# A change to a kernel

A Trainium2 kernel in raw Bass. Each change is traced through the code before it is run; then its result is given, and at the end why.

## The kernel

This version passes the check below. Parts that the changes do not touch are left out, as marked.

~~~python
from contextlib import ExitStack
import concourse.bass as bass
from concourse import mybir
F32 = mybir.dt.float32
F32R = mybir.dt.float32r
I32 = mybir.dt.int32
I16 = mybir.dt.int16
F16 = mybir.dt.float16
ALU = mybir.AluOpType
ACT = mybir.ActivationFunctionType
AX = mybir.AxisListType.X
ds = bass.ds
P = 128
EPS = 1e-5
HEADS = 8
def build(nc, x, src, dst, W_l, b_l, W_r, gamma0, beta0, Wq, Wk, Wv, gamma1, beta1, out):
    N, D = x.shape
    E = src.shape[0]
    DH = D // HEADS
    KC = D // P
    WINDOWS = -(-N // P)
    LAST = N - (WINDOWS - 1) * P
    WIDTH = D + HEADS
    G = 2
    GE = G * P
    GROUPS = -(-E // GE)
    U = 8
    H = 2
    ITERS = -(-(GROUPS + WINDOWS - 1) // U)
    STEPS = ITERS * U
    TCH = -(-(STEPS + U) // P)
    TS = TCH * P
    TAIL = (GROUPS + 1) * GE - E
    OUTSIDE = 1 << 14
    PAIRS = WINDOWS // 2
    NB = 4
    FOURS = WINDOWS // NB
    assert WINDOWS * WIDTH < 1 << 15 and N <= OUTSIDE and WINDOWS == 2 * PAIRS + 1 == NB * FOURS + 1 and TS <= 512 and GROUPS <= 512 and D == 512
    src_pad = nc.dram_tensor("src_pad", (GROUPS + 1, GE), I32).ap()
    dst_pad = nc.dram_tensor("dst_pad", (GROUPS + 1, GE), I32).ap()
    h0_d = nc.dram_tensor("h0_d", (WINDOWS * P, 2 * D), F16).ap()
    h1_d = nc.dram_tensor("h1_d", (WINDOWS * P, D), F32).ap()
    x1_d = nc.dram_tensor("x1_d", (WINDOWS * P, D), F32).ap()
    kv_d = nc.dram_tensor("kv_d", (WINDOWS * P, 2 * D), F32).ap()
    def sb(ctx, name, shape, dt=F32):
        return ctx.enter_context(nc.sbuf_tensor(name, shape, dt))
    def pb(ctx, name, shape):
        return ctx.enter_context(nc.psum_tensor(name, shape, F32))
    life = ExitStack()
    def sem(name):
        return life.enter_context(nc.semaphore(name))
    def sems(name, n):
        return [sem(f"{name}{k}") for k in range(n)]
    with life:
        sums = sb(life, "sums", [P, WINDOWS * WIDTH])
        src_t = sb(life, "src_t", [P, TS * G], I32)
        rel_t = sb(life, "rel_t", [P, TS * G])
        col_t = sb(life, "col_t", [1, TS], I16)
        par_t = sb(life, "par_t", [1, TS], I16)
        new_t = sb(life, "new_t", [1, TS], I16)
        zero = sb(life, "zero", [1, D], F32R)
        ident = sb(life, "ident", [P, P])
        ones = sb(life, "ones", [P, P])
        lane = sb(life, "lane", [P, P])
        layer, early = ExitStack(), ExitStack()
        A_bc = sb(layer, "A_bc0", [P, D])
        C_bc = sb(layer, "C_bc0", [P, D])
# ... lines 68 to 75 stand in the diff
        def alone(eng):
            eng.sem_inc(alone_count, 1)
        def window(w, width=D):
            return sums[:, ds(w * WIDTH, width)]
        def nc_block():
            def run(program):
                with nc.Block() as block:
                    program(block)
            return run
        def prepare(w_l16, w_r16, bias, unscale):
            with ExitStack() as ctx:
                w_raw = sums[:, 0:2 * KC * D].rearrange("p (k c d) -> p k c d", k=2, c=KC)
                big = sb(ctx, "big", [P, 2, KC])
                top = sb(ctx, "top", [P, KC])
                base2 = sb(ctx, "base2", [P, KC], I32)
                grow = sb(ctx, "grow", [P, KC])
                diag = sb(ctx, "diag", [P, KC, P])
                b_row = sb(ctx, "b_row", [1, D])
                slot_i = sb(ctx, "slot_i", [1, TS], I16)
                before_g = sb(ctx, "before_g", [P, GROUPS])
                NCH = -(-GROUPS * G // P)
                nat_i, nat_f = (sums[:, 2 * KC * D + k * NCH * P:2 * KC * D + (k + 1) * NCH * P].rearrange("p (c e) -> p c e", e=P) for k in range(2))
                nat_i = nat_i.bitcast(I32)
                fill = sb(ctx, "fill", [1, 2, TAIL], I32)
                first_i = sb(ctx, "first_i", [1, GROUPS], I32)
                first = sb(ctx, "first", [1, GROUPS])
                bound = sb(ctx, "bound", [P, 1])
                part = sb(ctx, "part", [P, 1])
                before = sb(ctx, "before", [P, GROUPS])
                cnt = sb(ctx, "cnt", [P, 1])
                pos = sb(ctx, "pos", [P, 1])
                step = sb(ctx, "step", [P, TS])
                passed = sb(ctx, "passed", [P, TS])
                grp = sb(ctx, "grp", [1, TS])
                grp_c = sb(ctx, "grp_c", [1, TS])
                neg = sb(ctx, "neg", [1, TS])
                win = sb(ctx, "win", [1, TS])
                grp_col = sb(ctx, "grp_col", [P, TCH], I32)
                win_col = sb(ctx, "win_col", [P, TCH])
                eidx = sb(ctx, "eidx", [P, 2, TCH, GE], I32)
                rel = sb(ctx, "rel", [P, TCH, GE])
                inw = sb(ctx, "inw", [P, TCH, GE])
                off = sb(ctx, "off", [P, TCH, GE])
                idf = sb(ctx, "idf", [P, TCH, GE])
                ps_f = pb(ctx, "ps_f", [P, 512])
                ps_b = pb(ctx, "ps_b", [P, 512])
                ps_c = pb(ctx, "ps_c", [P, 512])
                ps_t = [pb(ctx, f"ps_t{k}", [P, 512]) for k in range(2)]
                ps_w = [pb(ctx, f"ps_w{k}", [P, 512]) for k in range(2)]
                ps_g = pb(ctx, "ps_g", [P, 512])
                w_in, b_in, nat_in = sems("w_in0", 2), sem("b_in0"), sem("nat_in")
                w_scaled, w_turned, w_high, w_split, spread, unscaled, grown, freed = (
                    sem(n + "0") for n in ("w_scaled", "w_turned", "w_high", "w_split", "spread", "unscaled", "grown", "freed"))
                ended, summed_g, nat_made = sem("ended"), sem("summed_g"), sem("nat_made")
                w16 = (w_l16, w_r16)
                filled, padded, got_first = sem("filled"), sem("padded"), sem("got_first")
                made, const = sem("made"), sem("const")
# ... lines 133 to 137 left out
                def _(block):
                    @block.sync
                    def _(sp):
# ... lines 141 to 156 left out
                        for c in range(NCH):
                            n = min(P, GROUPS * G - c * P)
# ... lines 159 to 169 left out
                    def _(pool):
                        nc.gpsimd.memset(fill[:, 0, :], 0).then_inc(filled, 1)
                        nc.gpsimd.memset(fill[:, 1, :], WINDOWS * P).then_inc(filled, 1)
                        nc.gpsimd.memset(ident[:, :], 0.0).then_inc(made, 1)
# ... lines 174 to 177 left out
                        nc.gpsimd.iota(step[:, :], pattern=[[1, TS]], base=0, channel_multiplier=0, **exact).then_inc(const, 1)
                        nc.gpsimd.iota(lane[:, :], pattern=[[1, P]], base=0, channel_multiplier=0, **exact).then_inc(const, 1)
                        pool.wait_ge(made, 1)
# ... lines 181 to 190 left out
                    def _(pe):
                        pe.wait_ge(const, 6)
                        pe.wait_ge(first_f, 1)
                        nc.tensor.matmul(ps_f[:, 0:GROUPS], ones[0:1, :], first[0:1, :], start=True, stop=True).then_inc(first_b, 1)
                        pe.wait_ge(counted, 1)
                        nc.tensor.matmul(ps_b[:, 0:TS], ones[0:WINDOWS - 1, :], passed[0:WINDOWS - 1, :],
# ... lines 197 to 204 left out
                        nc.tensor.matmul(ps_g[:, 0:GROUPS], ones[0:WINDOWS - 1, :], before_g[0:WINDOWS - 1, :],
# ... lines 206 to 212 left out
                                last = nc.tensor.transpose(ps_w[n % 2][:, o * P:(o + 1) * P], w_raw[:, k, o, c * P:(c + 1) * P], ident[:, :])
                            last.then_inc(w_turned, 1)
                        pe.wait_ge(spread, KC)
                        for c in range(KC):
                            last = nc.tensor.matmul(ps_f[:, c * P:(c + 1) * P], ones[:, :], diag[:, c, :], start=True, stop=True)
                        last.then_inc(unscaled, 1)
                        pe.wait_ge(b_in, 16)
                        pe.wait_ge(freed, 1)
                        nc.tensor.matmul(ps_b[:, :], ones[0:1, :], b_row[0:1, :], start=True, stop=True).then_inc(unscaled, 1)
                        for n, (table, c) in enumerate((t, c) for t in range(2) for c in range(TCH)):
                            if n < TCH:
                                pe.wait_ge(masked, c + 1)
                            if n >= 2:
                                pe.wait_ge(stored, n - 1)
                            given = (rel, idf)[table][:, c, :]
                            for g in range(G):
                                last = nc.tensor.transpose(ps_t[n % 2][:, g * P:(g + 1) * P],
                                                           given[:, g * P:(g + 1) * P], ident[:, :])
                            last.then_inc(turned, 1)
                        pe.wait_ge(nat_made, 1)
                        for c in range(NCH):
                            n = min(P, GROUPS * G - c * P)
                            pe.wait_ge(stored, 2 * TCH + c - 1)
                            nc.tensor.transpose(ps_t[c % 2][:, 0:n], nat_f[0:n, c, :], ident[0:n, 0:n]).then_inc(turned, 1)
                    @block.vector
                    def _(dve):
                        done = [0]
                        def then(ins):
                            done[0] += 1
                            ins.then_inc(chain, 1)
                            dve.wait_ge(chain, done[0])
                        dve.wait_ge(const, 6)
                        dve.wait_ge(got_first, 16)
                        nc.vector.tensor_copy(first[:, :], first_i[:, :]).then_inc(first_f, 1)
                        dve.wait_ge(first_b, 1)
                        then(nc.vector.tensor_scalar(before[:, :], ps_f[:, 0:GROUPS], bound[:, 0:1], None, ALU.is_lt))
                        then(nc.vector.tensor_reduce(cnt[:, :], before[:, :], AX, ALU.add))
                        then(nc.vector.tensor_tensor(pos[:, :], cnt[:, :], part[:, :], ALU.add))
                        nc.vector.tensor_scalar(passed[:, :], step[:, :], pos[:, 0:1], None, ALU.is_ge).then_inc(counted, 1)
                        dve.wait_ge(summed_b, 1)
                        then(nc.vector.tensor_tensor(grp[:, :], step[0:1, :], ps_b[0:1, 0:TS], ALU.subtract))
                        then(nc.vector.tensor_scalar(neg[:, :], grp[:, :], 0.0, None, ALU.is_lt))
                        then(nc.vector.tensor_tensor(win[:, :], ps_b[0:1, 0:TS], neg[:, :], ALU.subtract))
                        then(nc.vector.tensor_scalar(col_t[:, :], win[:, :], float(WIDTH), None, ALU.mult))
                        nc.vector.tensor_scalar(grp_c[:, :], grp[:, :], 0.0, float(GROUPS), ALU.max, ALU.min).then_inc(table_row, 1)
                        then(nc.vector.tensor_copy(win_t[:, :], win[:, :]))
                        then(nc.vector.tensor_scalar(par_t[:, :], win_t[:, :], 1, None, ALU.bitwise_and))
                        then(nc.vector.tensor_scalar(par_t[:, :], par_t[:, :], float(D), None, ALU.mult))
                        then(nc.vector.memset(zero[:, :].bitcast(F32), 0.0))
                        then(nc.vector.memset(new_t[:, 0:1], 1))
                        then(nc.vector.tensor_tensor(new_t[:, 1:TS], win[:, 1:TS], win[:, 0:TS - 1], ALU.not_equal))
                        dve.wait_ge(cols_ps, 1)
                        then(nc.vector.tensor_copy(grp_col[:, :], ps_c[:, 0:2 * TCH:2]))
                        then(nc.vector.tensor_scalar(win_col[:, :], ps_c[:, 2 * TCH:4 * TCH:2], float(P), None, ALU.mult))
                        dve.sem_inc(cols_sb, 1)
                        nc.vector.tensor_scalar(before_g[:, :], step[:, 0:GROUPS], 1.0, cnt[:, 0:1], ALU.add, ALU.is_ge).then_inc(ended, 1)
                        for k in range(3):
# ... lines 270 to 278 stand in the diff
                        for k in range(2):
                            dve.wait_ge(w_in[k], 16)
                            then(nc.vector.tensor_reduce(big[:, k, :], w_raw[:, k, :, :], AX, ALU.max, apply_absolute_value=True))
                        then(nc.vector.tensor_tensor(top[:, :], big[:, 0, :], big[:, 1, :], ALU.max))
                        then(nc.vector.tensor_scalar(top[:, :], top[:, :], 2.0 ** -100, None, ALU.max))
                        then(nc.vector.tensor_scalar(base2[:, :], top[:, :].bitcast(I32), 0x7F800000, None, ALU.bitwise_and))
                        then(nc.vector.reciprocal(grow[:, :], base2[:, :].bitcast(F32)))
                        then(nc.vector.tensor_scalar(grow[:, :], grow[:, :], 1024.0, None, ALU.mult))
                        dve.sem_inc(grown, 1)
                        for c in range(KC):
                            nc.vector.tensor_scalar(diag[:, c, :], ident[:, :], base2[:, c:c + 1].bitcast(F32), None, ALU.mult).then_inc(spread, 1)
                        for n in range(2 * KC):
                            dve.wait_ge(w_high, n + 1)
                            nc.vector.tensor_tensor(w16[n // KC][:, 1, n % KC, :], ps_w[n % 2][:, :], w16[n // KC][:, 0, n % KC, :],
                                                    ALU.subtract).then_inc(w_split, 1)
                        dve.sem_inc(freed, 1)
                        dve.wait_ge(unscaled, 2)
                        then(nc.vector.tensor_scalar(unscale[:, :], ps_f[:, 0:D], 2.0 ** -5, None, ALU.mult))
                        then(nc.vector.reciprocal(bias[:, :], unscale[:, :]))
                        then(nc.vector.tensor_tensor(bias[:, :], bias[:, :], ps_b[:, 0:D], ALU.mult))
                        dve.wait_ge(nat_in, 16 * NCH)
                        n = GROUPS * G - (NCH - 1) * P
                        nc.vector.tensor_copy(nat_f[:, 0:NCH - 1, :], nat_i[:, 0:NCH - 1, :])
                        nc.vector.tensor_copy(nat_f[0:n, NCH - 1, :], nat_i[0:n, NCH - 1, :]).then_inc(nat_made, 1)
                        dve.wait_ge(rows_got, 16 * 2 * TCH)
                        for c in range(TCH):
                            then(nc.vector.tensor_scalar(rel[:, c, :], eidx[:, 1, c, :], win_col[:, c:c + 1], None, ALU.subtract))
                            then(nc.vector.tensor_scalar(inw[:, c, :], rel[:, c, :], 0.0, None, ALU.is_ge))
                            then(nc.vector.scalar_tensor_tensor(off[:, c, :], rel[:, c, :], float(P), inw[:, c, :],
                                                                ALU.is_lt, ALU.mult))
                            then(nc.vector.tensor_scalar(inw[:, c, :], off[:, c, :], -float(OUTSIDE), float(OUTSIDE),
                                                         ALU.mult, ALU.add))
                            nc.vector.tensor_tensor(idf[:, c, :], eidx[:, 0, c, :], inw[:, c, :], ALU.add).then_inc(masked, 1)
                        for n, (table, c) in enumerate((t, c) for t in range(2) for c in range(TCH)):
                            dve.wait_ge(turned, n + 1)
                            to = (rel_t, src_t)[table][:, c * P * G:(c + 1) * P * G]
                            nc.vector.tensor_copy(to.rearrange("p (s g) -> p g s", g=G),
                                                  ps_t[n % 2][:, 0:GE].rearrange("p (g s) -> p g s", g=G)).then_inc(stored, 1)
                        for c in range(NCH):
                            n = min(P, GROUPS * G - c * P)
                            dve.wait_ge(turned, 2 * TCH + c + 1)
                            nc.vector.tensor_copy(nat_t[:, c * P:c * P + n], ps_t[c % 2][:, 0:n]).then_inc(stored, 1)
        def dense(A_bc, C_bc):
            M = 3
            given = (Wq, Wk, Wv)
            with ExitStack() as ctx:
                w_hi = sb(ctx, "w_hi", [P, M, KC, D], F32R)
                w_lo = sb(ctx, "w_lo", [P, M, KC, D], F32R)
                x_sb = sb(ctx, "x_sb", [P, 2, D])
                x1 = sb(ctx, "x1_sb", [P, 2, D])
                h = sb(ctx, "h", [P, 2, D])
                st = sb(ctx, "st", [P, 6])
                mv = sb(ctx, "mv", [P, 2])
                sd = sb(ctx, "sd", [P, 1])
                rs = sb(ctx, "rs", [P, 2])
                nb = sb(ctx, "nb", [P, 2])
                hT_hi = sb(ctx, "hT_hi", [P, 2, D], F32R)
# ... lines 336 to 349 left out
                turned, high, split, made, by_act, by_dve = (
# ... lines 351 to 354 left out
                def q_part(w, part):
                    return slots[:, ds(w * 2 * WIDTH + part * D, D)]
                @nc_block()
                def _(block):
                    @block.sync
                    def _(sp):
                        def load(w, par, n=P):
                            if later(w):
                                sp.wait_ge(t_made, w - 1)
                            sp.dma_start(x_sb[0:n, par, :], x[ds(w * P, n), :]).then_inc(x_in[par], 16)
                        def keep(w, par):
                            sp.wait_ge(h_made, w + 1)
                            sp.dma_start(x1_d[ds(w * P, P), :], x1[:, par, :]).then_inc(kept[par], 16)
                            sp.dma_start(h1_d[ds(w * P, P), :], h[:, par, :]).then_inc(kept[par], 16)
                        def store(w, par):
                            sp.wait_ge(by_act, w + 1)
                            sp.wait_ge(by_dve, w + 1)
                            sp.dma_start(kv_d[ds(w * P, P), :], o_sb[:, par, :, :].rearrange("p a d -> p (a d)")).then_inc(stored[par], 16)
# ... lines 373 to 397 left out
                    def _(pool):
                        def shift(w, i, par):
                            pool.wait_ge(x_in[par], 16 * (i + 1))
                            nc.gpsimd.tensor_tensor(x_sb[:, par, :], x_sb[:, par, :], C_bc[:, :], ALU.add).then_inc(t_sum, 1)
# ... lines 402 to 406 left out
                    def _(dve):
# ... lines 408 to 414 left out
                        nc.vector.tensor_scalar(grow[:, 0, :], norm2, -1.0, float(199 << 23), ALU.mult, ALU.add).then_inc(grown, 1)
                        nc.vector.tensor_scalar(grow[:, 1, :], norm2, float(52 << 23), None, ALU.add).then_inc(grown, 1)
                        dve.wait_ge(grown, 3)
                        for k in range(2):
                            dve.wait_ge(w_in[k], 16)
                            nc.vector.tensor_tensor(w_st[k][:, :, :], w_st[k][:, :, :],
                                                    grow[:, k, :].bitcast(F32).unsqueeze(1).to_broadcast([P, KC, D]),
                                                    ALU.mult).then_inc(w_grown, 1)
# ... lines 423 to 425 left out
                        def statistics(w, i, par):
                            at = w * 6
                            def then(ins, k):
                                ins.then_inc(normal, 1)
                                dve.wait_ge(normal, at + k)
                            if later(w):
                                dve.wait_ge(kept[par], 32 * i)
                            then(nc.vector.tensor_tensor(x1[:, par, :], window(w), A_bc[:, :], ALU.mult), 1)
                            dve.wait_ge(t_sum, w + 1)
                            then(nc.vector.tensor_tensor(x1[:, par, :], x1[:, par, :], x_sb[:, par, :], ALU.add), 2)
# ... lines 436 to 439 left out
                            nc.vector.tensor_scalar(sd[:, :], mv[:, 1:2], EPS, None, ALU.add).then_inc(var_ready, 1)
# ... lines 441 to 444 left out
                            then(nc.vector.scalar_tensor_tensor(nb[:, par:par + 1], mv[:, 0:1], -1.0, rs[:, par:par + 1],
                                                                ALU.mult, ALU.mult), 6)
                            dve.sem_inc(shift_ready, 1)
                        def split_h(w, par):
                            if later(w):
                                dve.wait_ge(made, M * (w - 1))
                            part_low(w, ps_t[par][:, :], hT_lo[:, par, :], hT_hi[:, par, :], high, split)
                        def read(w, i, par):
                            dve.wait_ge(made, M * w + 2)
# ... lines 454 to 477 left out
                    def _(act):
# ... lines 479 to 499 left out
                        def high_h(w, par):
                            act.wait_ge(turned, w + 1)
                            if later(w):
                                act.wait_ge(made, M * (w - 1))
                            nc.scalar.copy(hT_hi[:, par, :], ps_t[par][:, :]).then_inc(high, 1)
                        def read(w, i, par):
                            act.wait_ge(made, M * w + M)
# ... lines 507 to 529 left out
                    def _(pe):
# ... lines 531 to 540 left out
                        def products(w, par):
# ... lines 542 to 545 left out
                            for k in range(M):
# ... lines 547 to 551 left out
                                last.then_inc(made, 1)
# ... lines 553 to 562 left out
        def embed():
            XB = 3
            with ExitStack() as ctx:
# ... lines 566 to 578 left out
                def slot(w, part, n=1):
                    return slots[:, ds(w * 2 * WIDTH + part * D, n * D)]
# ... lines 581 to 583 left out
                def _(block):
                    @block.sync
                    def _(sp):
                        def load(q, buf):
                            if not below(q, XB):
                                sp.wait_ge(h_made, NB * (q - XB + 1))
                            sp.dma_start(x_sb[:, buf, :, :], x[ds(q * NB * P, NB * P), :].rearrange("(b p) d -> p b d", p=P)).then_inc(x_in[buf], 16)
                        def store(w):
                            sp.wait_ge(split, w + 1)
                            sp.dma_start(h0_d[ds(w * P, P), :], slot(w, 0, 2)).then_inc(stored, 16)
# ... lines 594 to 610 left out
                    def _(dve):
# ... lines 612 to 616 left out
                        def variances(q, n):
                            dve.wait_ge(joined, q * NB + n)
                            nc.vector.tensor_scalar(sd[:, 0:n], mv[:, 0:n, 1], EPS, None, ALU.add).then_inc(var_ready, 1)
                        def scales(q, buf, n):
# ... lines 621 to 623 left out
                            nc.vector.scalar_tensor_tensor(nb[:, buf, 0:n], mv[:, 0:n, 0], -1.0, rs[:, buf, 0:n],
                                                           ALU.mult, ALU.mult).then_inc(shift_ready, 1)
# ... lines 626 to 677 left out
        def aggregate(w_l16, w_r16, bias, S1, S2):
            with ExitStack() as ctx:
# ... lines 680 to 705 left out
                def _(block):
                    @block.gpsimd
                    def _(pool):
                        for n in range(GROUPS):
# ... lines 710 to 715 left out
                    def _(sp):
                        LAG = U // 2
                        def pass_on(n, i, u, release=True):
                            sp.wait_ge(rows_in[u], 16 * G * (i + 1))
                            sp.sem_inc(ready, 1)
                            if release:
                                last = sp.value_load(last_t[0:1, ds(n - LAG, 1)], min_val=1, max_val=U + STEPS)
# ... lines 723 to 726 left out
                        with sp.Fori(1, GROUPS // U) as i:
                            for u in range(U):
                                pass_on(i * U + u, i, u)
                        for n in range(GROUPS // U * U, GROUPS):
# ... lines 731 to 750 left out
                    def _(dve):
# ... lines 752 to 757 left out
                        def one_hot(i, u):
                            s = i * U + u
                            dve.wait_ge(ps_made, s + 1)
                            nc.vector.tensor_tensor(hot[:, u, :, :], lane[:, :].unsqueeze(1).to_broadcast([P, G, P]),
                                                    rel_t[:, ds(s * G, G)].unsqueeze(2).to_broadcast([P, G, P]),
                                                    ALU.is_equal).then_inc(hot_made, 1)
                        def degree(w, par):
                            dve.wait_ge(averaged, w + 2)
                            nc.vector.tensor_scalar(rd[:, :], psc[:, ds(par, 1)], 1.0, None, ALU.max).then_inc(counted, 1)
# ... lines 767 to 772 left out
                        def flush(w, n=P):
                            base = w * IN_FLUSH
                            to, kept = sums[:, ds(w * WIDTH, D)], sums[0:n, ds(w * WIDTH, D)]
                            dve.wait_ge(products, w + 2)
                            nc.vector.scalar_tensor_tensor(pre[:, :], ps_z[:, :], 2.0 ** -15, bias[:, :], ALU.mult, ALU.add).then_inc(flushing, 1)
# ... lines 778 to 781 left out
                            nc.vector.tensor_tensor(S1[0:n, :], S1[0:n, :], kept, ALU.add).then_inc(flushing, 1)
                            nc.vector.tensor_tensor(sq[0:n, :], kept, kept, ALU.mult).then_inc(flushing, 1)
                            dve.wait_ge(flushing, base + 4)
                            nc.vector.tensor_tensor(S2[0:n, :], S2[0:n, :], sq[0:n, :], ALU.add).then_inc(flushing, 1)
                        def close_before(s):
                            [new] = load_values(mybir.EngineType.DVE, past_t[0], s, 1, 1)
                            with dve.If(new):
                                w = dve.value_load(back_t[0][0:1, ds(s, 1)], min_val=0, max_val=WINDOWS - 1)
                                [par] = load_values(mybir.EngineType.DVE, par_t, s - 1, 1, D)
# ... lines 791 to 793 left out
                                [second] = load_values(mybir.EngineType.DVE, past_t[1], s, 1, 1)
                                with dve.If(second):
                                    low_parts(dve.value_load(back_t[1][0:1, ds(s, 1)], min_val=0, max_val=WINDOWS - 1))
                                [third] = load_values(mybir.EngineType.DVE, past_t[2], s, 1, 1)
                                with dve.If(third):
                                    flush(dve.value_load(back_t[2][0:1, ds(s, 1)], min_val=0, max_val=WINDOWS - 1))
                        for u in range(U):
                            one_hot(0, u)
                            if u > BEHIND:
                                close_before(u - BEHIND)
                        with dve.Fori(1, ITERS) as i:
                            for u in range(U):
                                one_hot(i, u)
                                close_before(i * U + u - BEHIND)
                        for s in range(STEPS - BEHIND, STEPS):
                            close_before(s)
                        dve.wait_ge(ps_made, U + STEPS)
                        degree(WINDOWS - 1, (WINDOWS - 1) % 2 * D)
                        low_parts(WINDOWS - 2)
                        flush(WINDOWS - 3)
                        low_parts(WINDOWS - 1)
                        flush(WINDOWS - 2)
                        flush(WINDOWS - 1, LAST)
                    @block.tensor
                    def _(pe):
                        pe.sem_inc(ps_made, U)
                        pe.sem_inc(products, 1)
                        pe.wait_ge(const, 2)
                        def turn(w):
                            pe.wait_ge(averaged, w + 3)
                            pe.wait_ge(low, w + 1)
                            for c in range(KC):
                                for part in range(2):
                                    nc.tensor.matmul(ps_h0[:, c * P:(c + 1) * P], slots[:, ds(w * 2 * WIDTH + part * D + c * P, P)], ident16[:, :],
                                                     start=(part == 0), stop=(part == 1))
                            for c in range(KC):
                                last = nc.tensor.transpose(ps_m0[:, c * P:(c + 1) * P], mean[:, c * P:(c + 1) * P], ident[:, :])
                            last.then_inc(turned, 1)
                        def multiply(w):
                            pe.wait_ge(low, w + 2)
                            pe.wait_ge(taken, w + 1)
                            for k, (given, weights) in enumerate(((hT, w_r16), (mT, w_l16))):
                                for c in range(KC):
                                    for part, of in ((0, 0), (0, 1), (1, 0)):
                                        last = nc.tensor.matmul(ps_z[:, :], given[:, part, c * P:(c + 1) * P], weights[:, of, c, :],
                                                                start=(k == c == part == of == 0), stop=(k == 1 and c == KC - 1 and part == 1))
                            last.then_inc(products, 1)
                        def open_window(s, par):
                            [third] = load_values(mybir.EngineType.PE, past_t[2], s, 1, 1)
                            with pe.If(third):
                                multiply(pe.value_load(back_t[2][0:1, ds(s, 1)], min_val=0, max_val=WINDOWS - 1))
                            [second] = load_values(mybir.EngineType.PE, past_t[1], s, 1, 1)
                            with pe.If(second):
                                turn(pe.value_load(back_t[1][0:1, ds(s, 1)], min_val=0, max_val=WINDOWS - 1))
                            w = pe.value_load(win_t[0:1, ds(s, 1)], min_val=0, max_val=WINDOWS - 1)
                            pe.wait_ge(averaged, w + 1)
                            nc.tensor.matmul(pss[:, ds(par, D)], zero[0:1, 0:P], zero[0:1, :], start=True, stop=False, skip_group_check=True)
                            nc.tensor.matmul(psc[:, ds(par, 2)], zero[0:1, 0:P], zero[0:1, 0:2], start=True, stop=False, skip_group_check=True)
# ... lines 852 to 861 stand in the diff
                                pe.wait_ge(ready, need)
                                for g in range(G):
                                    for part in range(2):
                                        nc.tensor.matmul(pss[:, ds(par, D)], hot[:, u, g, :], rows[:, ds(ring + (g * 2 + part) * D, D)],
                                                         start=False, stop=(g == G - 1 and part == 1), skip_group_check=True)
                                    last = nc.tensor.matmul(psc[:, ds(par, 2)], hot[:, u, g, :], ones16[:, :],
                                                            start=False, stop=(g == G - 1), skip_group_check=True)
                                last.then_inc(ps_made, 1)
                        multiply(WINDOWS - 3)
                        turn(WINDOWS - 2)
                        multiply(WINDOWS - 2)
                        turn(WINDOWS - 1)
                        multiply(WINDOWS - 1)
        def load_values(engine, table, s, n, most):
            _, values = nc.values_load_multi_w_load_instructions(
                table[0:1, ds(s, n)], engines=[engine], min_val=0, max_val=most,
                skip_runtime_bounds_check_because="a step's window is one of 0..WINDOWS-1 by how the tables are made")
            return values
        def column_sums(pe, ps, ready, lead, summed):
            def total(w, n=P):
                pe.wait_ge(ready, w + lead + 1)
                nc.tensor.matmul(ps[:, :], ones[0:n, :], window(w)[0:n, :], start=isinstance(w, int) and w == 0,
                                 stop=isinstance(w, int) and w == WINDOWS - 1).then_inc(summed, 1)
            for w in range(NB):
                total(w)
            with pe.Fori(1, FOURS) as i:
                for b in range(NB):
                    total(NB * i + b)
            total(WINDOWS - 1, LAST)
        def share_of(S1, ps):
            nc.vector.tensor_scalar(S1[:, :], ps[:, :], 1.0 / P, None, ALU.mult)
        def batch_norm(tag, before, gamma, beta, after):
            with ExitStack() as ctx:
                A_bc = sb(ctx, "A_bc" + tag, [P, D])
                C_bc = sb(ctx, "C_bc" + tag, [P, D])
                with ExitStack() as inner:
                    S1 = sb(inner, "S1" + tag, [P, D])
                    S2 = sb(inner, "S2" + tag, [P, D])
                    before(S1, S2)
                    coefficients(tag, gamma, beta, S1, S2, A_bc, C_bc)
                after(A_bc, C_bc)
        def coefficients(tag, gamma, beta, S1, S2, A_bc, C_bc, unscale=None):
            with ExitStack() as ctx:
                gb = sb(ctx, "gb" + tag, [1, 2, D])
                mu = sb(ctx, "mu" + tag, [P, D])
                var = sb(ctx, "var" + tag, [P, D])
                ps_s = [pb(ctx, f"ps_s{tag}{k}", [P, 512]) for k in range(4)]
                gb_in, tot, chain, var_ready, dev_ready = (sem(n + tag) for n in ("gb_in", "tot", "cchain", "bn_var", "bn_dev"))
                @nc_block()
                def _(block):
                    @block.sync
                    def _(sp):
                        for k, v in enumerate((gamma, beta)):
                            sp.dma_start(gb[:, k, :], v[:].rearrange("(a n) -> a n", a=1)).then_inc(gb_in, 16)
                    @block.tensor
                    def _(pe):
                        nc.tensor.matmul(ps_s[0][:, :], ones[:, :], S1[:, :], start=True, stop=True).then_inc(tot, 1)
# ... lines 919 to 923 left out
                    def _(dve):
                        done = [0]
                        def then(ins):
                            done[0] += 1
                            ins.then_inc(chain, 1)
                            dve.wait_ge(chain, done[0])
                        dve.wait_ge(tot, 1)
                        then(nc.vector.tensor_scalar(mu[:, :], ps_s[0][:, :], 1.0 / N, None, ALU.mult))
                        then(nc.vector.tensor_tensor(var[:, :], mu[:, :], mu[:, :], ALU.mult))
                        dve.wait_ge(tot, 2)
                        then(nc.vector.scalar_tensor_tensor(var[:, :], ps_s[1][:, :], 1.0 / N, var[:, :], ALU.mult, ALU.subtract))
                        if unscale is not None:
                            then(nc.vector.tensor_tensor(var[:, :], var[:, :], unscale[:, :], ALU.mult))
                            then(nc.vector.tensor_tensor(var[:, :], var[:, :], unscale[:, :], ALU.mult))
                        nc.vector.tensor_scalar(var[:, :], var[:, :], 0.0, EPS, ALU.max, ALU.add).then_inc(var_ready, 1)
# ... lines 939 to 941 left out
                        then(nc.vector.tensor_tensor(A_bc[:, :], ps_s[2][:, :], var[:, :], ALU.mult))
                        if unscale is not None:
                            then(nc.vector.tensor_tensor(A_bc[:, :], A_bc[:, :], unscale[:, :], ALU.mult))
                        then(nc.vector.tensor_tensor(mu[:, :], mu[:, :], A_bc[:, :], ALU.mult))
# ... lines 946 to 950 left out
        def attend():
            HA = 5
            AHEAD = 4
            with ExitStack() as ctx:
# ... lines 955 to 977 left out
                def _(block):
# ... lines 979 to 1032 left out
                    def _(dve):
# ... lines 1034 to 1036 left out
                        def one_hot(s, i, u):
                            dve.wait_ge(ps_made, s + 1)
                            nc.vector.tensor_tensor(hot[:, u, :, :], lane[:, :].unsqueeze(1).to_broadcast([P, G, P]),
                                                    rel_t[:, ds(s * G, G)].unsqueeze(2).to_broadcast([P, G, P]),
                                                    ALU.is_equal).then_inc(hot_made, 1)
                        def multiply(s, i, u):
# ... lines 1043 to 1045 left out
                            nc.vector.tensor_tensor(k, k, ps_q[u % 2][:, :].rearrange("p (g d) -> p g d", g=G), ALU.mult).then_inc(multiplied, 1)
                        def scale(s, i, u):
# ... lines 1048 to 1050 left out
                            nc.vector.tensor_tensor(v, v, w.unsqueeze(3).to_broadcast([P, G, HEADS - HA, DH]), ALU.mult)
# ... lines 1052 to 1054 left out
                        def reduce(s, i, u):
                            dve.wait_ge(multiplied, s + 3)
                            nc.vector.tensor_reduce(score[:, u, :].rearrange("p (g h) -> p g h", g=G),
                                                    kv[:, u, :, 0:D].rearrange("p g (h d) -> p g h d", h=HEADS),
                                                    AX, ALU.add).then_inc(reduced, 1)
# ... lines 1060 to 1062 left out
                        def flush(at, par):
                            nc.vector.tensor_reduce(sums[:, ds(at + D, HEADS)], psc[:, 0:2 * HEADS].rearrange("p (t h) -> p h t", t=2),
                                                    AX, ALU.add)
                            nc.vector.tensor_copy(sums[:, ds(at, D)], pss[:, ds(par, D)])
                        def flush_ended(s, i, u):
                            if not isinstance(s, int) or s:
                                [new] = load_values(mybir.EngineType.DVE, new_t, s, 1, 1)
                                with dve.If(new):
                                    [at] = load_values(mybir.EngineType.DVE, col_t, s - 1, 1, (WINDOWS - 1) * WIDTH)
                                    [par] = load_values(mybir.EngineType.DVE, par_t, s - 1, 1, D)
# ... lines 1073 to 1094 left out
                    def _(pe):
# ... lines 1096 to 1103 left out
                        def expand(s, i, u):
                            [col] = load_values(mybir.EngineType.PE, col_t, s, 1, (WINDOWS - 1) * WIDTH)
                            pe.wait_ge(copied, s + 2)
                            pe.wait_ge(multiplied, s + 1)
                            for g in range(G):
                                for k in range(2):
                                    last = nc.tensor.matmul(ps_q[u % 2][:, g * D:(g + 1) * D], hotT[:, u % 2, g * P:(g + 1) * P],
                                                            slots[:, ds(col * 2 + k * D, D)], start=(k == 0), stop=(k == 1))
                            last.then_inc(expanded, 1)
                        def total(s, i, u):
                            [par] = load_values(mybir.EngineType.PE, par_t, s, 1, D)
                            [new] = load_values(mybir.EngineType.PE, new_t, s, 1, 1)
                            pe.wait_ge(clipped, s + 1)
                            with pe.If(new):
                                nc.tensor.matmul(pss[:, ds(par, D)], zero[0:1, 0:P], zero[0:1, :], start=True, stop=False, skip_group_check=True)
# ... lines 1119 to 1123 left out
                            for g in range(G):
                                nc.tensor.matmul(pss[:, ds(par, D)], hot[:, u, g, :].bitcast(F32), kv[:, u, g, D:2 * D],
# ... lines 1126 to 1138 left out
        def attended(S1, S2):
            with ExitStack() as ctx:
# ... lines 1141 to 1143 left out
                zero2, h_in, inverse, weighted, made, squared, summed1, summed2 = (
# ... lines 1145 to 1147 left out
                def _(block):
                    @block.sync
                    def _(sp):
                        def load(w, b):
                            sp.wait_ge(made, w + 1)
                            sp.dma_start(h1[:, b, :], h1_d[ds(w * P, P), :]).then_inc(h_in[b], 16)
# ... lines 1154 to 1158 left out
                    def _(pool):
                        nc.gpsimd.memset(S2[:, :], 0.0).then_inc(zero2, 1)
                        pool.wait_ge(zero2, 1)
                        def add_square(w, b, n=P):
                            pool.wait_ge(squared, w + 1)
                            nc.gpsimd.tensor_tensor(S2[0:n, :], S2[0:n, :], sq[0:n, b, :], ALU.add).then_inc(summed2, 1)
# ... lines 1165 to 1170 left out
                    def _(pe):
                        column_sums(pe, ps_1, made, NB, summed1)
                    @block.scalar
                    def _(act):
                        def square(w, b):
                            act.wait_ge(made, w + NB + 1)
# ... lines 1177 to 1187 left out
                    def _(dve):
                        dve.sem_inc(made, NB)
                        weights = sums[:, :].rearrange("p (w c) -> p w c", c=WIDTH)[:, :, D:WIDTH]
                        nc.vector.tensor_scalar(weights, weights, 1e-6, None, ALU.add).then_inc(inverse, 1)
# ... lines 1192 to 1194 left out
                        def weight(w):
                            v = window(w).rearrange("p (h d) -> p h d", h=HEADS)
                            z = sums[:, ds(w * WIDTH + D, HEADS)].unsqueeze(2).to_broadcast([P, HEADS, DH])
                            nc.vector.tensor_tensor(v, v, z, ALU.mult).then_inc(weighted, 1)
                        def add_h1(w, i, b):
                            dve.wait_ge(h_in[b], 16 * (i + 1))
                            dve.wait_ge(weighted, w + 1)
                            nc.vector.tensor_tensor(window(w), window(w), h1[:, b, :], ALU.add).then_inc(made, 1)
# ... lines 1203 to 1210 left out
        def finish(A_bc, C_bc):
            with ExitStack() as ctx:
# ... lines 1213 to 1216 left out
                def _(block):
                    @block.sync
                    def _(sp):
                        def load(w, b):
                            sp.wait_ge(done, w + 1)
                            sp.dma_start(x1[:, b, :], x1_d[ds(w * P, P), :]).then_inc(x_in[b], 16)
# ... lines 1223 to 1227 left out
                    def _(act):
                        def store(w, b, n=P):
                            act.wait_ge(done, w + NB + 1)
                            act.dma_start(out[ds(w * P, n), :], o[0:n, b, :]).then_inc(stored[b], 16)
# ... lines 1232 to 1238 left out
                    def _(pool):
                        def shift(w, i, b):
                            pool.wait_ge(x_in[b], 16 * (i + 1))
                            nc.gpsimd.tensor_tensor(x1[:, b, :], x1[:, b, :], C_bc[:, :], ALU.add).then_inc(shifted, 1)
# ... lines 1243 to 1247 left out
                    def _(dve):
                        dve.sem_inc(done, NB)
                        def scale(w):
                            nc.vector.tensor_tensor(window(w), window(w), A_bc[:, :], ALU.mult).then_inc(scaled, 1)
                        def add(w, i, b):
# ... lines 1253 to 1256 left out
                            nc.vector.tensor_tensor(o[:, b, :], window(w), x1[:, b, :], ALU.add).then_inc(done, 1)
                        scale(0)
                        for w in range(NB):
                            scale(w + 1)
                            add(w, 0, w)
                        with dve.Fori(1, FOURS) as i:
                            for b in range(NB):
                                scale(NB * i + b + 1)
                                add(NB * i + b, i, b)
                        add(WINDOWS - 1, FOURS, 0)
        with layer:
            with early, ExitStack() as front:
# ... lines 1269 to 1298 left out
~~~

## The check

Each version is built for the chip and then run in the instruction-level simulator with its race detector on. The run must end, and the outputs must be finite and agree with the reference within bounds. A version can fail by a data race, a semaphore race, a deadlock, NaN or inf, wrong values, a read of memory that it has not written, or a refusal by the build. The simulator fills memory that was never written with NaN and refuses most reads of bytes that still belong to an earlier tile.

## Change 1, to the kernel above

~~~diff
--- before.py
+++ after.py
@@ -68,8 +68,7 @@
         win_t = sb(early, "win_t", [1, TS], I16)
         past_t = [sb(early, f"past_t{k}", [1, TS], I16) for k in range(3)]
         back_t = [sb(early, f"back_t{k}", [1, TS], I16) for k in range(3)]
-        need_t = sb(early, "need_t", [1, TS], I16)
-        ring_t = sb(early, "ring_t", [1, TS], I16)
+        use_t = sb(early, "use_t", [1, 4 * TS], I16)
         last_t = sb(early, "last_t", [1, TS], I16)
         nat_t = sb(early, "nat_t", [P, GROUPS * G], I32)
         alone_count = sem("alone_count")
@@ -270,9 +269,11 @@
                             then(nc.vector.tensor_scalar(back_t[k][:, :], win[:, :], -(k + 1.0), 0.0, ALU.add, ALU.max))
                             then(nc.vector.scalar_tensor_tensor(past_t[k][:, :], win[:, :], k + 1.0, new_t[:, :], ALU.is_ge, ALU.mult))
                         then(nc.vector.tensor_scalar(slot_i[:, :], grp[:, :], 0.0, float(GROUPS - 1), ALU.max, ALU.min))
-                        then(nc.vector.tensor_scalar(need_t[:, :], slot_i[:, :], 1.0, None, ALU.add))
+                        nc.vector.tensor_copy(use_t[:, 0::4], par_t[:, :])
+                        nc.vector.tensor_copy(use_t[:, 1::4], new_t[:, :])
+                        then(nc.vector.tensor_scalar(use_t[:, 2::4], slot_i[:, :], 1.0, None, ALU.add))
                         then(nc.vector.tensor_scalar(slot_i[:, :], slot_i[:, :], U - 1, None, ALU.bitwise_and))
-                        then(nc.vector.tensor_scalar(ring_t[:, :], slot_i[:, :], float(G * 2 * D), None, ALU.mult))
+                        then(nc.vector.tensor_scalar(use_t[:, 3::4], slot_i[:, :], float(G * 2 * D), None, ALU.mult))
                         dve.wait_ge(summed_g, 1)
                         then(nc.vector.scalar_tensor_tensor(last_t[:, 0:GROUPS], step[0:1, 0:GROUPS], float(U + 1), ps_g[0:1, 0:GROUPS],
                                                             ALU.add, ALU.add))
@@ -852,10 +853,9 @@
                         with pe.Fori(0, ITERS) as i:
                             for u in range(U):
                                 s = i * U + u
-                                [par] = load_values(mybir.EngineType.PE, par_t, s, 1, D)
-                                [new] = load_values(mybir.EngineType.PE, new_t, s, 1, 1)
-                                [ring] = load_values(mybir.EngineType.PE, ring_t, s, 1, (U - 1) * G * 2 * D)
-                                need = pe.value_load(need_t[0:1, ds(s, 1)], min_val=1, max_val=GROUPS)
+                                par, new, need, ring = load_values(mybir.EngineType.PE, use_t, s * 4, 4, (U - 1) * G * 2 * D)
+                                par = nc.s_assert_within(par, 0, D, skip_runtime_bounds_check_because="0 or D by how the tables are made")
+                                need = nc.s_assert_within(need, 1, GROUPS)
                                 with pe.If(new):
                                     open_window(s, par)
                                 pe.wait_ge(hot_made, s + 1)
~~~

### Trace

1. The diff, hunk by hunk.
- Allocation: `need_t` and `ring_t`, each [1, TS] I16 in `early`, go. `use_t` [1, 4 * TS] I16 in `early` comes.
- `prepare`, vector engine: two unsignalled `tensor_copy` instructions put `par_t` and `new_t` into columns 0 and 1 of each group of four in `use_t`. The two former writes of `need_t` and `ring_t` go to columns 2 and 3.
- `aggregate`, tensor engine loop: three one-element `load_values` and one `value_load` become one four-element `load_values` at `s * 4`. Then come two `s_assert_within` calls, on `par` and on `need`.
- No PSUM bank, semaphore or wait is added.

2. Space. The old pair took 2 * TS * 2 = 4 * TS bytes per partition and the new table takes 8 * TS. The growth is 4 * TS bytes, and `TS <= 512` bounds it at 2048 bytes. N and E are not printed and several allocations in `aggregate` are left out, so the total cannot be formed. The growth is small against the usable 208 KiB. Nothing printed shows an overflow, yet this stays a small residual risk.

3. Slices. Does each strided slice have TS elements? The row has 4 * TS.
- `0::4` gives 0, 4, ..., 4*TS-4: TS elements.
- `1::4` ends at 4*TS-3, `2::4` at 4*TS-2, `3::4` at 4*TS-1: TS each.
The inputs `par_t`, `new_t` and `slot_i` are [1, TS], so shapes match. Strided slices on a free axis already occur in `ps_c[:, 0:2 * TCH:2]`. The element type is 2 bytes, and starts 0, 2, 4 and 6 bytes from the tensor base are multiples of the element size, as operand alignment requires. All operands are SBUF, so the PSUM rule on narrow writes does not apply.

4. Sources of the two copies. `par_t` is last written by `then(nc.vector.tensor_scalar(par_t[:, :], par_t[:, :], float(D), ...))`. `new_t` is written by `then(nc.vector.memset(new_t[:, 0:1], 1))` and `then(nc.vector.tensor_tensor(new_t[:, 1:TS], ...))`. Each `then` increments `chain` and waits for the new count before the next vector instruction. The copies stand far below those waits, after the three-trip `back_t`/`past_t` loop. The same-engine read-after-write that the Trainium skill warns about on VectorE is therefore covered by a semaphore. Both sources are complete, element 0 included.

5. Source of column 2. `then(nc.vector.tensor_scalar(slot_i[:, :], grp[:, :], 0.0, float(GROUPS - 1), ...))` waits before the copies. The two copies neither read nor write `slot_i`. Column 2 receives `slot_i + 1` under a `then`, so the in-place `bitwise_and` on `slot_i` starts only after that read ended. Column 3 then reads the masked `slot_i`, again after a `then`. For group 0 the row has need 1 and ring 0. For group 9 it has need 10 and ring (9 & 7) * 2048 = 2 * 2048 wrongly written; see the next step.

6. Correction to step 5: 9 & 7 is 1, so ring is 1 * G * 2 * D = 1 * 2048 = 2048. The largest ring value is 7 * 2048 = 14336, equal to `(U - 1) * G * 2 * D`, and fits I16. Need is at most GROUPS <= 512. Par is 0 or 512. All are exact in the fp32 datapath and match the old tables value for value.

7. Do the unsignalled copies race with anything? The four vector writes of `use_t` touch disjoint element sets: byte residues 0, 2, 4, 6 modulo 8. No two write the same byte, so their mutual order is irrelevant unless a checker works by enclosing ranges, which nothing printed indicates. Next question: are the copies complete before the tensor engine reads them? The reader is in `aggregate`, a later block. Within the vector queue, which the Trainium skill gives as strict FIFO, the copies are followed by the `use_t[:, 2::4]` write that increments `chain`, by the wait on it, and by many more signalled instructions. A next op held by the pipeline's drain starts after the earlier one; the skill does note that an unheld one starts earlier. Here a whole chain of waited instructions lies between the copies and the end of the block. The same shape also appears for `nat_f`: an unsignalled copy followed by a copy with `.then_inc(nat_made, 1)`, on which the tensor engine depends. The block boundary also lies between the copies and the read. No race follows from the lines.

8. Who reads between? No engine in `prepare` reads `use_t`. The old `need_t` and `ring_t` readers in the printed code are only the two replaced loads. The sync engine's `pass_on` uses `last_t`. Lines 710 to 715 and 723 to 726 are left out; no guess is made about them.

9. The load, by trips, with U = 8.
- i = 0, u = 0: s = 0, offset 0, four elements 0..3 = par[0], new[0] = 1, need[0], ring[0].
- i = 1, u = 3: s = 11, offset 44, elements 44..47 = row 11.
- last: s = STEPS - 1, elements 4*STEPS-4..4*STEPS-1. `TCH = -(-(STEPS + U) // P)` makes TS >= STEPS + 8, so this lies inside 4 * TS and was written.
The unpacking order `par, new, need, ring` equals columns 0, 1, 2, 3.

10. Ranges. `load_values` now marks all four with 0..14336. `par` feeds `ds(par, D)` and `ds(par, 2)`, where a range of 14336 would exceed `pss`. The line `nc.s_assert_within(par, 0, D, ...)` narrows it to the former range before any use. `need` is narrowed to 1..GROUPS as `value_load` had it, and real values satisfy that: slot is clamped to 0..GROUPS-1 before adding 1. `ring` keeps its former upper bound. `new` is wider, 0..14336, but only goes to `pe.If(new)`, which tests a value that is 0 or 1 in the table. The `skip_runtime_bounds_check_because` keyword is used on the load helper already; its acceptance by `s_assert_within` is not shown by printed lines, and no evidence stands against it.

11. Registers. Before, par, new, ring and need were all loaded ahead of `pe.If(new)`, and par, ring and need lived across it. The new code holds the same four values. `open_window` loads `third`, `second` and `w` as before. Peak demand is about equal, though four destinations of one call may be held together.

12. Control flow and semaphores. `open_window(s, par)`, `pe.wait_ge(hot_made, s + 1)`, `pe.wait_ge(ready, need)` and the matmuls are unchanged. The wait on `ready` gets the same value. No wait disappeared with the removed loads, and the vector `chain` count rises by the same number of `then` calls, two for two.

13. Lifetime. `use_t` lives in `early`, like `win_t` and `past_t`, which `aggregate` also reads. `attend` reads `par_t`, `new_t` and `col_t`, which are in `life` and still written. Nothing reads released bytes.

14. Weighing. The riskiest new access is the tensor engine's four-element read, whose columns 0 and 1 come from unsignalled copies. The line `then(nc.vector.tensor_scalar(use_t[:, 2::4], ...))` and the waits after it, with the end of the block, close that. Residual risks are 2 KiB or less of added space and the builder's handling of the new assertion call. No printed line leads to a failure, so the forecast is a pass.

Verdict before the run: it passes the check (chance of passing: 84 in 100).

### Result

The version passed the check. It also gave the right result on a Trainium2 chip.

## Why change 1 passed

A near version read memory that it had not written, or went out of bounds:

~~~text
RuntimeError: Attempt to read data for sbuf tensor all_t (id: 26) accessed memory that's uninitialized
~~~

From that version to this one:

~~~diff
--- before.py
+++ after.py
@@ -69,7 +69,5 @@
         past_t = [sb(early, f"past_t{k}", [1, TS], I16) for k in range(3)]
         back_t = [sb(early, f"back_t{k}", [1, TS], I16) for k in range(3)]
-        need_t = sb(early, "need_t", [1, TS], I16)
-        all_t = sb(early, "all_t", [1, TS * 3], I16)
-        ring_t = sb(early, "ring_t", [1, TS], I16)
+        use_t = sb(early, "use_t", [1, 4 * TS], I16)
         last_t = sb(early, "last_t", [1, TS], I16)
         nat_t = sb(early, "nat_t", [P, GROUPS * G], I32)
@@ -272,7 +270,9 @@
                             then(nc.vector.scalar_tensor_tensor(past_t[k][:, :], win[:, :], k + 1.0, new_t[:, :], ALU.is_ge, ALU.mult))
                         then(nc.vector.tensor_scalar(slot_i[:, :], grp[:, :], 0.0, float(GROUPS - 1), ALU.max, ALU.min))
-                        then(nc.vector.tensor_scalar(need_t[:, :], slot_i[:, :], 1.0, None, ALU.add))
+                        nc.vector.tensor_copy(use_t[:, 0::4], par_t[:, :])
+                        nc.vector.tensor_copy(use_t[:, 1::4], new_t[:, :])
+                        then(nc.vector.tensor_scalar(use_t[:, 2::4], slot_i[:, :], 1.0, None, ALU.add))
                         then(nc.vector.tensor_scalar(slot_i[:, :], slot_i[:, :], U - 1, None, ALU.bitwise_and))
-                        then(nc.vector.tensor_scalar(ring_t[:, :], slot_i[:, :], float(G * 2 * D), None, ALU.mult))
+                        then(nc.vector.tensor_scalar(use_t[:, 3::4], slot_i[:, :], float(G * 2 * D), None, ALU.mult))
                         dve.wait_ge(summed_g, 1)
                         then(nc.vector.scalar_tensor_tensor(last_t[:, 0:GROUPS], step[0:1, 0:GROUPS], float(U + 1), ps_g[0:1, 0:GROUPS],
@@ -854,7 +854,7 @@
                             for u in range(U):
                                 s = i * U + u
-                                par, new, ring = load_values(mybir.EngineType.PE, all_t, s * 3, 3, (U - 1) * G * 2 * D)
+                                par, new, need, ring = load_values(mybir.EngineType.PE, use_t, s * 4, 4, (U - 1) * G * 2 * D)
                                 par = nc.s_assert_within(par, 0, D, skip_runtime_bounds_check_because="0 or D by how the tables are made")
-                                need = pe.value_load(need_t[0:1, ds(s, 1)], min_val=1, max_val=GROUPS)
+                                need = nc.s_assert_within(need, 1, GROUPS)
                                 with pe.If(new):
                                     open_window(s, par)
~~~

The place most easily broken is the packed table itself. The tensor engine now takes all four values of a step from `use_t` at `s * 4`, so every column must be written under that name before `aggregate`.

The near version shows the danger. It allocated `all_t` with `TS * 3` columns and read it with `load_values(..., all_t, s * 3, 3, ...)`. No line in its diff writes `all_t`, and the passing kernel has none. Its message names that tensor: "sbuf tensor all_t (id: 26) accessed memory that's uninitialized".

Here the two `tensor_copy` lines fill `use_t[:, 0::4]` and `use_t[:, 1::4]`, and the two `tensor_scalar` lines fill `2::4` and `3::4`. Each slice has TS elements, and together they cover the 4 * TS row. The order matches `par, new, need, ring`, and TS >= STEPS + U keeps the last read inside.

The sources are complete because their writes went through `then`. The copies carry no increment of their own. The signalled vector writes behind them, those through `then` each followed by a wait on `chain`, and the end of the block stand between them and the reader. `s_assert_within` restores the narrow ranges of `par` and `need`. The rule that a read needs an earlier write comes from the check and the message.

The trace in hindsight. The forecast was right. Steps 3, 4, 5 and 9 decided it: full columns, finished sources, matching unpack order. Step 5's "2 * 2048 wrongly written" for group 9 is false: 9 & 7 = 1, so the ring is 2048, as step 6 already corrected. Step 10's claim that 14336 "would exceed `pss`" holds although the allocation is left out: `pss` is a matmul output, and a PSUM partition has 16 KiB, or 4096 fp32 values. Step 2 could form no space total, and step 11's register demand was an estimate. Step 7 relied on queue order and the block boundary for the unsignalled copies. The pass settles that the space suffices, that registers suffice, that `s_assert_within` accepts the skip keyword, and that the race detector accepts the copies. The chip result was right as well.

To carry over. When separate lookup tables are merged into one interleaved table, check that every column has a writer under the new name before the first load, and that slices, stride and unpacking order agree. Then check that any unsignalled writer is followed, ahead of the reader, by signalled compute work or a signalled drain that the reader waits for, or by the end of the block.
